# First image's q/k projection moved to direct fp32 matmuls, with the q/k weight split rebuilt on GpSimd and the start-up waits on TensorE rearranged

A Trainium2 kernel in raw Bass, reviewed for correctness before it was run.

## The reference

~~~python
import numpy as np
import jax
import jax.numpy as jnp
def _softmax(x, axis=-1):
    return jax.nn.softmax(x, axis=axis)
def _gelu(x):
    return jax.nn.gelu(x, approximate=True)
def _silu(x):
    return jax.nn.silu(x)
def _sigmoid(x):
    return jax.nn.sigmoid(x)
def _layernorm(x, axis=-1, eps=1e-05):
    m = jnp.mean(x, axis=axis, keepdims=True)
    v = jnp.var(x, axis=axis, keepdims=True)
    return (x - m) / jnp.sqrt(v + eps)
def _scatter_add(tgt, idx, src, axis=0):
    return tgt.at[idx].add(src)
def _segment_sum(src, seg, n):
    return jax.ops.segment_sum(src, seg, n)
kernel_name = 'mk_conv_seq_d1_conv_nchw512_r2_c1aab3'
def setup_inputs(seed: int=0):
    np.random.seed(seed)
    _w = jnp.asarray
    def _rec_inputs():
        import jax
        import jax.numpy as jnp
        _gk = jax.random.key(seed)
        x = 7.22e-05 + 1 * jax.random.normal(jax.random.fold_in(_gk, 1), (4, 256, 32, 32), jnp.float32)
        return x
    x = _rec_inputs()
    def _L0_conv_setup():
        import jax, jax.numpy as jnp
        import numpy as np
        C = 256
        CQK = C // 8
        key = jax.random.key(seed)
        ks = jax.random.split(key, 7)
        s = 0.02
        x = jax.random.normal(ks[0], (4, C, 32, 32), dtype=jnp.float32)
        Wq = jax.random.normal(ks[1], (CQK, C), dtype=jnp.float32) * s
        bq = jnp.zeros((CQK,), dtype=jnp.float32)
        Wk = jax.random.normal(ks[2], (CQK, C), dtype=jnp.float32) * s
        bk = jnp.zeros((CQK,), dtype=jnp.float32)
        Wv = jax.random.normal(ks[3], (C, C), dtype=jnp.float32) * s
        bv = jnp.zeros((C,), dtype=jnp.float32)
        return {'x': x, 'Wq': Wq, 'bq': bq, 'Wk': Wk, 'bk': bk, 'Wv': Wv, 'bv': bv}
    _L0_conv_all = _L0_conv_setup()
    _L0_conv_in = {k: v for k, v in _L0_conv_all.items() if k in ('Wq', 'bq', 'Wk', 'bk', 'Wv', 'bv')}
    del _L0_conv_all
    return {'x': x, 'L0_conv_Wq': _L0_conv_in['Wq'], 'L0_conv_bq': _L0_conv_in['bq'], 'L0_conv_Wk': _L0_conv_in['Wk'], 'L0_conv_bk': _L0_conv_in['bk'], 'L0_conv_Wv': _L0_conv_in['Wv'], 'L0_conv_bv': _L0_conv_in['bv']}
def reference(x, L0_conv_Wq, L0_conv_bq, L0_conv_Wk, L0_conv_bk, L0_conv_Wv, L0_conv_bv):
    import jax
    import jax.numpy as jnp
    def _L0_conv_ref(x, Wq, bq, Wk, bk, Wv, bv):
        import jax, jax.numpy as jnp
        import numpy as np
        C = 256
        CQK = C // 8
        B, Cc, W, H = x.shape
        N = W * H
        xf = x.reshape(B, Cc, N)
        q = jnp.einsum('oc,bcn->bon', Wq, xf) + bq[None, :, None]
        k = jnp.einsum('oc,bcn->bon', Wk, xf) + bk[None, :, None]
        v = jnp.einsum('oc,bcn->bon', Wv, xf) + bv[None, :, None]
        scores = jnp.einsum('bqi,bqj->bij', q, k)
        attn = jax.nn.softmax(scores, axis=-1)
        out = jnp.einsum('bcj,bij->bci', v, attn)
        return out.reshape(B, Cc, W, H) + x
    def _gn(v, G=32, eps=1e-05):
        B_, C_, H_, W_ = v.shape
        g = v.reshape(B_, G, C_ // G, H_, W_)
        m = jnp.mean(g, axis=(2, 3, 4), keepdims=True)
        s = jnp.var(g, axis=(2, 3, 4), keepdims=True)
        return ((g - m) / jnp.sqrt(s + eps)).reshape(v.shape)
    def _ln_c(v, eps=1e-06):
        m = jnp.mean(v, axis=1, keepdims=True)
        s = jnp.var(v, axis=1, keepdims=True)
        return (v - m) / jnp.sqrt(s + eps)
    def _ln_t(v, eps=1e-05):
        m = jnp.mean(v, axis=-1, keepdims=True)
        s = jnp.var(v, axis=-1, keepdims=True)
        return (v - m) / jnp.sqrt(s + eps)
    def _to_tokens(v):
        B_, C_, H_, W_ = v.shape
        return v.reshape(B_, C_, H_ * W_).transpose(0, 2, 1)
    def _from_tokens(t, like):
        B_, C_, H_, W_ = like.shape
        return t.transpose(0, 2, 1).reshape(B_, C_, H_, W_)
    x = _L0_conv_ref(x, L0_conv_Wq, L0_conv_bq, L0_conv_Wk, L0_conv_bk, L0_conv_Wv, L0_conv_bv)
    return x
_drawn_inputs = setup_inputs
def setup_inputs(seed=0):
    import zlib
    import numpy as np
    out = dict(_drawn_inputs(seed))
    spreads = {'L0_conv_bq': (0.0, 0.8), 'L0_conv_bk': (0.0, 0.8), 'L0_conv_bv': (0.0, 0.1)}
    factors = {'L0_conv_Wq': 4.268, 'L0_conv_Wk': 4.042, 'L0_conv_Wv': 3.241}
    for name, (base, spread) in spreads.items():
        noise = np.random.default_rng([zlib.crc32(name.encode()), seed]).standard_normal(out[name].shape)
        drawn = base * np.exp(spread * noise) if base else spread * noise
        out[name] = jnp.asarray(drawn.astype(out[name].dtype))
    for name, factor in factors.items():
        out[name] = (out[name] * factor).astype(out[name].dtype)
    return out
~~~

## The kernel before

This version passed the check below.

Parts that the change does not touch are left out, as marked.

~~~python
from contextlib import ExitStack
import concourse.bass as bass
from concourse import mybir
def nonlocal_attention(nc, x, small, wv_t, out):
    fp32 = mybir.dt.float32
    fp32r = mybir.dt.float32r
    ALU = mybir.AluOpType
    ACT = mybir.ActivationFunctionType
    AX = mybir.AxisListType
    P = 128
    BATCH, C, N = x.shape
    CQK = C // 8
    CT = C // P
    HALF = N // 2
    QUARTER = N // 4
    JT = N // P
    TH = JT // 2
    VT = HALF // C
    PER = 2 * JT
    TILES = BATCH * PER
    RING = 8
    AHEAD = 2
    SHIFT = 3 * CQK
    K_A = SHIFT
    K_B = SHIFT + 2
    DMA = 16
    HI, LO = 0, 1
    SQUARE = 32
# ... lines 29 to 32 left out
    S, QK, V = "scores", "project q, k", "project v"
    FRONT = {0: (S, 6, 0), 1: (S, 7, 0), 2: (QK, 0, 1), 3: (QK, 1, 1), 5: (V, 0, 1),
             6: (S, 0, 1), 7: (S, 1, 1), 8: (S, 2, 1), 9: (S, 3, 1), 11: (S, 4, 1),
             13: (S, 5, 1), 15: (V, 1, 1)}
    SLOT = {item[:2]: (n + 1) % 2 for n, item in enumerate(FRONT.values())}
    FIRST_FRONT = FRONT | {0: (S, 5, 0), 1: (S, 6, 0), 2: (S, 7, 0), 3: (QK, 0, 1), 4: (QK, 1, 1)}
    CUT_X = (8, 11, 12, 13)
    SPLIT_X = {9: (0,), 12: (1,), 13: (2,), 14: (3,)}
    EARLY = {9: (11, 12), 10: (13, 14), 11: (15,), 12: (), 13: ()}
    BLOCK = PER - 4
    x_v = x.rearrange("b (t p) n -> b p t n", p=P)
    out_v = out.rearrange("b (t p) n -> b p t n", p=P)
    ctx = ExitStack()
    with ctx:
        def sb(name, shape, dt=fp32):
            return ctx.enter_context(nc.sbuf_tensor(name, shape, dt))
        def sem(name):
            return ctx.enter_context(nc.semaphore(name))
        x_sb = sb("x_sb", [P, BATCH, CT, N])
        x_hi = sb("x_hi", [P, 2, CT, N], fp32r)
        x_lo = sb("x_lo", [P, 2, CT, N], fp32r)
        small_sb = sb("small_sb", [P, CT * 2 * CQK + 2 + CT])
        bias = small_sb[:, CT * 2 * CQK:CT * 2 * CQK + 2]
        bv_sb = small_sb[:, CT * 2 * CQK + 2:CT * 2 * CQK + 2 + CT]
        wqk_hi = sb("wqk_hi", [P, CT, P], fp32r)
        wqk_lo = sb("wqk_lo", [P, CT, P], fp32r)
        wqk_pair = sb("wqk_pair", [P, CT, P], fp32r)
        qk_rest = sb("qk_rest", [P, N])
        wv = sb("wv", [P, CT, C])
        wv_hi = sb("wv_hi", [P, CT, C], fp32r)
        wv_lo = sb("wv_lo", [P, CT, C], fp32r)
        idle = sb("idle", [P, QUARTER], mybir.dt.bfloat16)
        eye = sb("eye", [P, P])
        eye_r = sb("eye_r", [P, P], fp32r)
        qk_parts = sb("qk_parts", [P, N], fp32r)
        q_a = sb("q_a", [P, N], fp32r)
        k_a = sb("k_a", [P, N], fp32r)
        q_b = sb("q_b", [P, N], fp32r)
        k_b = sb("k_b", [P, N], fp32r)
        v_hi = sb("v_hi", [P, 2, JT, C], fp32r)
        v_lo = sb("v_lo", [P, 2, JT, C], fp32r)
        dump = sb("dump", [P, 2, N])
        negmax = sb("negmax", [P, JT])
        rowsum = sb("rowsum", [P, JT])
        logsum = sb("logsum", [P, JT])
        shift = sb("shift", [P, JT])
        shift_parts = sb("shift_parts", [P, JT, SQUARE], fp32r)
        shift_rows = sb("shift_rows", [P, 2, P])
        inv = sb("inv", [P, TH])
        inv_all = sb("inv_all", [P, HALF])
        undivided = sb("undivided", [P, CT, HALF])
        inv_row = nc.dram_tensor("inv_row", [HALF], fp32, kind="Internal").ap()
        w_full = sb("w_full", [P, RING, HALF])
        w_hi = sb("w_hi", [P, RING, HALF], fp32r)
        w_lo = sb("w_lo", [P, RING, HALF], fp32r)
        acc = ctx.enter_context(nc.psum_tensor("acc", [P, CT, HALF], fp32))
        st = ctx.enter_context(nc.psum_tensor("st", [P, 2, HALF], fp32))
        slot = [ctx.enter_context(nc.psum_tensor(f"slot{i}", [P, N], fp32)) for i in range(2)]
        x0_in = [sem(f"x0_in{c}") for c in range(CT)]
        x1_in = sem("x1_in")
        x_in = sem("x_in")
        small_in = sem("small_in")
        wv_in = sem("wv_in")
        idle_made = sem("idle_made")
        eye_made = sem("eye_made")
        eye_cut = sem("eye_cut")
        ones_put = sem("ones_put")
        wqk_cut = sem("wqk_cut")
        wqk_split = sem("wqk_split")
        pair_made = sem("pair_made")
        wv_cut = sem("wv_cut")
        wv_split = sem("wv_split")
        x0_cut = sem("x0_cut")
        x0_split = sem("x0_split")
        x1_cut = sem("x1_cut")
        x1_split = sem("x1_split")
        x_cut = sem("x_cut")
        x_split = sem("x_split")
        k_hi_put = sem("k_hi_put")
        k_lo_put = sem("k_lo_put")
        q_hi_put = sem("q_hi_put")
        q_lo_put = sem("q_lo_put")
        q_dup_put = sem("q_dup_put")
        q2_full_put = sem("q2_full_put")
        q2_hi_put = sem("q2_hi_put")
        q2_lo_put = sem("q2_lo_put")
        q2_dup_put = sem("q2_dup_put")
        qk_ready = sem("qk_ready")
        qk_cut_done = sem("qk_cut_done")
        qk_rested = sem("qk_rested")
# ... lines 123 to 170 left out
        Q_PARTS = (quarter(0), quarter(1), cols(1))
# ... lines 172 to 178 left out
        FIRST_HOME = {0: flat(acc), 1: slot[0][:, :], 2: flat(st), 3: flat(acc),
                      4: slot[1][:, :], 5: slot[0][:, :], 6: slot[1][:, :], 7: slot[0][:, :]}
        FIRST_V = (slot[1][:, cols(1)], slot[1][:, cols(0)], slot[0][:, cols(0)], slot[0][:, cols(1)])
# ... lines 182 to 185 left out
        LAST_PIECES = ((slice(0, QUARTER),), (slice(QUARTER, QUARTER + P), slice(QUARTER + P, HALF)))
# ... lines 187 to 192 left out
        def v_home(b, i):
            return FIRST_V[i] if b == 0 else slot[SLOT[V, i // 2]][:, cols(1 - i % 2)]
        def qk_home(b, h):
            return slot[SLOT[QK, h] if b else h][:, 0:HALF]
        def blocks(engine, dst, row, src_row, h, done):
            engine.dma_start(dst[row * CQK:(row + 1) * CQK, cols(h)].bitcast(fp32),
                             qk_parts[src_row * CQK:(src_row + 1) * CQK, cols(h)].bitcast(fp32)).then_inc(done, DMA)
        CUT_COUNT, SPLIT_COUNT = [], []
# ... lines 201 to 207 left out
        def wait_ring(engine, n):
            if n >= RING:
                engine.wait_ge(av_done, n - RING + 1)
        def send_rows(engine, b, h, parts=(HI, LO), done=None):
            engine.wait_ge(shift_turned, 2 * b + h)
            if b:
# ... lines 214 to 222 left out
        def _(sp):
            for c in range(CT):
                sp.dma_start(x_sb[:, 0, c, :], x_v[0, :, c, :]).then_inc(x0_in[c], DMA)
            sp.dma_start(wv[:, :, :], wv_t).then_inc(wv_in, DMA)
            sp.wait_ge(wv_in, DMA)
            sp.dma_start(x_sb[:, 1, :, :], x_v[1]).then_inc(x1_in, DMA)
            def first_stacks(b):
                sp.wait_ge(scores_ready, JT * b)
# ... lines 231 to 237 left out
                for h in range(2):
                    sp.wait_ge(qk_split, 2 * (b - 1) + h + 1)
                    blocks(sp, k_a, 1, 2, h, ka_in[h])
                    blocks(sp, q_a, 2, 3, h, qa_in[h])
            def second_stack(dst, src, h, done):
                sp.dma_start(dst[0:SHIFT, cols(h)].bitcast(fp32), src[0:SHIFT, cols(h)].bitcast(fp32)).then_inc(done, DMA)
            for h in range(2):
                sp.wait_ge(k_lo_put, h + 1)
# ... lines 246 to 253 left out
                second_stack(q_b, q_a, h, qb_in[h])
            sp.dma_start(x_sb[:, 2, :, :], x_v[2]).then_inc(x_in, DMA)
            sp.wait_ge(inv_ready, 1)
            sp.dma_start(inv_row.rearrange("(p t) -> p t", p=P), inv[:, :]).then_inc(inv_put, DMA)
            sp.wait_ge(x_in, DMA)
            sp.dma_start(x_sb[:, 3, :, :], x_v[3]).then_inc(x_in, DMA)
            sp.wait_ge(inv_put, DMA)
            sp.dma_start(inv_all[:, :], inv_row.rearrange("(o n) -> o n", o=1).broadcast_to([P, HALF])).then_inc(inv_in, DMA)
            def send(b, h):
                if b == 0 and h == 0:
                    sp.wait_ge(first_half_made, CT)
                sp.wait_ge(acc_read, 2 * (2 * b + h) + 2)
                sp.dma_start(out_v[b, :, :, cols(h)], x_sb[:, b, :, cols(h)]).then_inc(out_sent[h], DMA)
            for b in range(BATCH - 1):
                first_stacks(b + 1)
# ... lines 269 to 291 left out
            sp.wait_ge(acc_read, 4 * BATCH - 1)
            sp.dma_start(out_v[BATCH - 1, :, 0, cols(1)], x_sb[:, BATCH - 1, 0, cols(1)]).then_inc(out_sent[1], DMA)
            sp.wait_ge(acc_read, 4 * BATCH + 1)
            sp.dma_start(out_v[BATCH - 1, :, 1, N - QUARTER:N - P], x_sb[:, BATCH - 1, 1, N - QUARTER:N - P]).then_inc(out_sent[1], DMA)
            for h in range(2):
                sp.wait_ge(out_sent[h], DMA * (BATCH + h))
            sp.wait_ge(quarter_sent, 2 * DMA)
        @block.gpsimd
        def _(pool):
            nc.gpsimd.memset(eye[:, :], 0.0).then_inc(eye_made, 1)
            pool.wait_ge(eye_made, 1)
            nc.gpsimd.affine_select(out=eye[:, :], in_=eye[:, :], compare_op=ALU.not_equal, fill=1.0,
                                    base=0, pattern=[[-1, P]], channel_multiplier=1).then_inc(eye_made, 1)
            pool.wait_ge(eye_made, 2)
            nc.gpsimd.tensor_copy(eye_r[:, :], eye[:, :]).then_inc(eye_cut, 1)
            pool.wait_ge(eye_cut, 1)
            nc.gpsimd.memset(k_b[SHIFT:K_B, :].bitcast(fp32), 1.0).then_inc(ones_put, 1)
            pool.wait_ge(ones_put, 1)
            def put_q_dup(i):
# ... lines 311 to 313 left out
            def split_q2():
                full, hi = qk_rest[2 * CQK:3 * CQK, cols(1)], q_a[2 * CQK:3 * CQK, cols(1)]
                pool.wait_ge(q2_full_put, 1)
                nc.gpsimd.tensor_copy(hi, full).then_inc(q2_hi_put, 1)
                pool.wait_ge(q2_hi_put, 1)
                nc.gpsimd.tensor_copy(q_a[0:CQK, cols(1)], hi.bitcast(fp32)).then_inc(q2_dup_put, 1)
                pool.wait_ge(q2_dup_put, 1)
                nc.gpsimd.tensor_tensor(q_a[CQK:2 * CQK, cols(1)], full, hi.bitcast(fp32),
                                        ALU.subtract).then_inc(q2_lo_put, 1)
            def second_blocks(b, h):
                pool.wait_ge(scores_ready, JT * b)
                pool.wait_ge(kb_in[h], DMA * b)
                pool.wait_ge(qb_in[h], DMA * b)
                pool.wait_ge(qk_cut_done, 2 * (b - 1) + h + 1)
                blocks(pool, k_a, 2, 0, h, k_dup_in[h])
                blocks(pool, q_a, 1, 1, h, q_dup_in[h])
            def split_w(n):
                if not split_by_pool(n):
                    return
                pool.wait_ge(exp_done, n + 1)
                wait_w_cut(pool, n)
                wait_ring(pool, n)
                r = n % RING
                nc.gpsimd.tensor_tensor(w_lo[:, r, :], w_full[:, r, :],
                                        w_hi[:, r, :].bitcast(fp32), ALU.subtract).then_inc(w_split_pool, 1)
            def cut_x1(i):
                if i == 0:
                    pool.wait_ge(x1_in, DMA)
                nc.gpsimd.tensor_copy(x_hi[:, 1, :, quarter(i)], x_sb[:, 1, :, quarter(i)]).then_inc(x1_cut, 1)
            def split_x1(i):
                pool.wait_ge(x1_cut, i + 1)
                nc.gpsimd.tensor_tensor(x_lo[:, 1, :, quarter(i)], x_sb[:, 1, :, quarter(i)],
                                        x_hi[:, 1, :, quarter(i)].bitcast(fp32), ALU.subtract).then_inc(x1_split, 1)
            for half, (parts, made) in enumerate(((wqk_hi, wqk_cut), (wqk_lo, wqk_split))):
                pool.wait_ge(made, 1)
                nc.gpsimd.tensor_copy(
                    wqk_pair[:, :, half * 2 * CQK:(half + 1) * 2 * CQK].rearrange("p c (g r) -> p c g r", g=2),
                    parts[:, :, :].bitcast(fp32).rearrange("p c (g d r) -> p c g d r", g=2, d=2)[:, :, :, 0, :],
                ).then_inc(pair_made, 1)
            pool.wait_ge(pair_made, 2)
            pool.wait_ge(wv_cut, 1)
            nc.gpsimd.tensor_tensor(wv_lo[:, :, :], wv[:, :, :], wv_hi[:, :, :].bitcast(fp32),
                                    ALU.subtract).then_inc(wv_split, 1)
            pool.wait_ge(wv_split, 1)
            put_q_dup(0)
            pool.wait_ge(q_dup_put, 1)
            put_q_dup(1)
            pool.wait_ge(q_dup_put, 2)
            split_q2()
            pool.wait_ge(q2_lo_put, 1)
            cut_x1(0)
            split_x1(0)
            pool.wait_ge(x1_split, 1)
            cut_x1(1)
            split_x1(1)
            pool.wait_ge(x1_split, 2)
            pool.wait_ge(shift_ready, 1)
            cut_x1(2)
            split_x1(2)
            pool.wait_ge(x1_split, 3)
# ... lines 374 to 381 left out
            for n in range(TH, TILES):
                b, more = n // PER, n // PER + 1 < BATCH
                if n % PER == JT:
                    send_rows(pool, b, 1, (HI, LO) if more else (LO,))
                    if more:
                        for h in range(2):
# ... lines 388 to 408 left out
        def _(act):
            act.dma_start(small_sb[:, :], small).then_inc(small_in, DMA)
            act.preload_act_table_set("natural_log_exp_and_others")
            for i in range(4):
                c, part = piece(i)
                act.wait_ge(x0_in[c], DMA)
                nc.scalar.activation(x_hi[:, 0, c, part], x_sb[:, 0, c, part], ACT.Copy).then_inc(x0_cut, 1)
            def cut_qk(b, h):
                act.wait_ge(qk_ready, 2 * b + h + 1)
                act.wait_ge(qb_in[h], DMA * b)
                act.wait_ge(kb_in[h], DMA * b)
                nc.scalar.activation(qk_parts[0:2 * CQK, cols(h)], qk_home(b, h)[0:2 * CQK, :],
                                     ACT.Identity, bias=bias[0:2 * CQK, 1:2]).then_inc(qk_cut_done, 1)
            def sum_exp(b, t):
                act.wait_ge(negmax_ready, JT * b + t + 1)
                if b == 0 and t in (2, 3):
                    act.wait_ge(rowsum_ready, t - 1)
                nc.scalar.activation(dump[:, t % 2, :], s_home(b, t), ACT.Exp,
                                     bias=negmax[:, t:t + 1], accum_out=rowsum[:, t:t + 1]).then_inc(rowsum_ready, 1)
            def log_sums(b, h):
                act.wait_ge(rowsum_ready, JT * b + TH * h + TH)
# ... lines 430 to 434 left out
            def add_bias(c):
                act.wait_ge(x0_split, 4)
                nc.scalar.activation(x_sb[:, 0, c, cols(0)], x_sb[:, 0, c, cols(0)],
                                     ACT.Identity, bias=bv_sb[:, c:c + 1]).then_inc(x0_biased, 1)
            def first_cut_v(i):
                act.wait_ge(v_ready, i + 1)
# ... lines 441 to 463 left out
            def put_k_hi(h):
                act.wait_ge(qk_ready, h + 1)
                nc.scalar.activation(k_a[0:2 * CQK, cols(h)], qk_home(0, h)[0:2 * CQK, :],
                                     ACT.Identity, bias=bias[0:2 * CQK, 0:1]).then_inc(k_hi_put, 1)
            def put_q_hi():
                act.wait_ge(q_lo_put, 1)
                nc.scalar.activation(q_a[2 * CQK:3 * CQK, Q_PARTS[1]], q_home(1),
                                     ACT.Identity, bias=bias[2 * CQK:3 * CQK, 0:1]).then_inc(q_hi_put, 1)
            def put_q2_full():
                act.wait_ge(qk_ready, 2)
                nc.scalar.activation(qk_rest[2 * CQK:3 * CQK, cols(1)], q_home(2),
                                     ACT.Identity, bias=bias[2 * CQK:3 * CQK, 0:1]).then_inc(q2_full_put, 1)
            act.wait_ge(wv_in, DMA)
            nc.scalar.activation(wv_hi[:, :, :], wv[:, :, :], ACT.Copy).then_inc(wv_cut, 1)
            act.wait_ge(small_in, DMA)
            put_k_hi(0)
            put_k_hi(1)
# ... lines 481 to 500 left out
                    if what == S:
                        sum_exp(b + image, t)
                        if t % TH == TH - 1:
                            log_sums(b + image, t // TH)
                    what, k, image = front(b, s)
                    if what == QK:
                        cut_qk(b + 1, k)
                    if what == V:
                        for i in (2 * k, 2 * k + 1):
                            cut_v(b + 1, i)
            for b in range(BATCH):
                turn(b)
            act.wait_ge(acc_read, 4 * BATCH)
            act.dma_start(out_v[BATCH - 1, :, 1, quarter(2)], x_sb[:, BATCH - 1, 1, quarter(2)]).then_inc(quarter_sent, DMA)
            act.wait_ge(acc_read, 4 * BATCH + 2)
            act.dma_start(out_v[BATCH - 1, :, 1, N - P:N], x_sb[:, BATCH - 1, 1, N - P:N]).then_inc(quarter_sent, DMA)
        @block.vector
        def _(dve):
            nc.vector.memset(idle[:, :], 0.0).then_inc(idle_made, 1)
            nc.vector.memset(shift_parts[:, :, :].bitcast(fp32), 0.0).then_inc(zeros_put, 1)
            dve.wait_ge(small_in, DMA)
            def twice(w):
                return w[:, :, :].rearrange("p c (g d r) -> p (c g) d r", g=2, d=2)
            wqk = small_sb[:, 0:CT * 2 * CQK].rearrange("p (g o r) -> p g o r", o=1, r=CQK)
            wqk = wqk.broadcast_to([P, CT * 2, 2, CQK])
            nc.vector.tensor_copy(twice(wqk_hi), wqk).then_inc(wqk_cut, 1)
            dve.wait_ge(wqk_cut, 1)
            nc.vector.tensor_tensor(twice(wqk_lo), wqk, twice(wqk_hi).bitcast(fp32),
                                    ALU.subtract).then_inc(wqk_split, 1)
            for i in range(4):
                c, part = piece(i)
                dve.wait_ge(x0_cut, i + 1)
                nc.vector.tensor_tensor(x_lo[:, 0, c, part], x_sb[:, 0, c, part],
                                        x_hi[:, 0, c, part].bitcast(fp32), ALU.subtract).then_inc(x0_split, 1)
            def split_x(b, i):
                dve.wait_ge(x_cut, 4 * (b - 2) + i + 1)
                nc.vector.tensor_tensor(x_lo[:, b % 2, :, quarter(i)], x_sb[:, b, :, quarter(i)],
                                        x_hi[:, b % 2, :, quarter(i)].bitcast(fp32), ALU.subtract).then_inc(x_split, 1)
            def put_k_lo(h):
                dve.wait_ge(k_hi_put, h + 1)
                nc.vector.scalar_tensor_tensor(
                    out=k_a[2 * CQK:3 * CQK, cols(h)], in0=qk_home(0, h)[0:CQK, :], scalar=bias[0:CQK, 0:1],
                    in1=k_a[0:CQK, cols(h)].bitcast(fp32), op0=ALU.add, op1=ALU.subtract).then_inc(k_lo_put, 1)
            def put_q_lo(i):
                dve.wait_ge(q_hi_put, i + 1)
                nc.vector.scalar_tensor_tensor(
                    out=q_a[CQK:2 * CQK, Q_PARTS[i]], in0=q_home(i), scalar=bias[2 * CQK:3 * CQK, 0:1],
                    in1=q_a[2 * CQK:3 * CQK, Q_PARTS[i]].bitcast(fp32),
                    op0=ALU.add, op1=ALU.subtract).then_inc(q_lo_put, 1)
            def split_qk(b, h):
                dve.wait_ge(qk_cut_done, 2 * (b - 1) + h + 1)
                nc.vector.scalar_tensor_tensor(
                    out=qk_rest[2 * CQK:P, cols(h)], in0=qk_home(b, h)[0:2 * CQK, :],
                    scalar=bias[0:2 * CQK, 1:2], in1=qk_parts[0:2 * CQK, cols(h)].bitcast(fp32),
                    op0=ALU.add, op1=ALU.subtract).then_inc(qk_rested, 1)
            def add_rest(b, h):
                dve.wait_ge(qk_rested, 2 * (b - 1) + h + 1)
                nc.vector.tensor_tensor(qk_parts[2 * CQK:P, cols(h)], qk_home(b, h)[2 * CQK:P, :],
                                        qk_rest[2 * CQK:P, cols(h)], ALU.add).then_inc(qk_split, 1)
            def row_max(b, t):
                dve.wait_ge(scores_ready, JT * b + t + 1)
                nc.vector.tensor_reduce(out=negmax[:, t:t + 1], in_=s_home(b, t),
                                        op=ALU.max, axis=AX.X, negate=True).then_inc(negmax_ready, 1)
            def first_shifts():
                dve.wait_ge(zeros_put, 1)
                dve.wait_ge(negmax_ready, TH)
                nc.vector.tensor_copy(shift_parts[:, 0:TH, HI], negmax[:, 0:TH]).then_inc(shift_cut, 1)
                dve.wait_ge(shift_cut, 1)
                nc.vector.tensor_tensor(shift_parts[:, 0:TH, LO], negmax[:, 0:TH],
                                        shift_parts[:, 0:TH, HI].bitcast(fp32), ALU.subtract).then_inc(shift_ready, 1)
            def invert_sums():
                dve.wait_ge(rowsum_ready, TH)
                nc.vector.reciprocal(inv[:, :], rowsum[:, 0:TH]).then_inc(inv_ready, 1)
            def shifts(b, h):
                part = slice(TH * h, TH * h + TH)
# ... lines 576 to 578 left out
                nc.vector.tensor_tensor(shift[:, part], negmax[:, part], logsum[:, part],
                                        ALU.subtract).then_inc(shift_full, 1)
                dve.wait_ge(shift_full, 2 * b + h)
                nc.vector.tensor_copy(shift_parts[:, part, HI], shift[:, part]).then_inc(shift_cut, 1)
                dve.wait_ge(shift_cut, 2 * b + h + 1)
                nc.vector.tensor_tensor(shift_parts[:, part, LO], shift[:, part],
                                        shift_parts[:, part, HI].bitcast(fp32), ALU.subtract).then_inc(shift_ready, 1)
            def first_cut_v(i):
                dve.wait_ge(v_ready, i + 1)
# ... lines 588 to 595 left out
            def split_v(b, i):
# ... lines 597 to 600 left out
                nc.vector.tensor_tensor(v_lo[:, b % 2, VT * i:VT * i + VT, :],
                                        v_home(b, i).rearrange("p (j c) -> p j c", c=C),
                                        v_hi[:, b % 2, VT * i:VT * i + VT, :].bitcast(fp32), ALU.subtract).then_inc(v_split, 1)
            def cut_w(n):
                if cut_by_act(n):
# ... lines 606 to 608 left out
                wait_ring(dve, n)
                nc.vector.tensor_copy(w_hi[:, r, :], w_full[:, r, :]).then_inc(w_cut_dve, 1)
            def split_w(n):
                if split_by_pool(n):
# ... lines 613 to 617 left out
                nc.vector.tensor_tensor(w_lo[:, r, :], w_full[:, r, :],
                                        w_hi[:, r, :].bitcast(fp32), ALU.subtract).then_inc(w_split_dve, 1)
            def finish_last(i):
                if i == 0:
# ... lines 622 to 631 left out
            def finish(b, h, c):
# ... lines 633 to 641 left out
                if (b, h) == (0, 0):
                    nc.vector.tensor_copy(undivided[:, c, :], acc[:, c, :]).then_inc(acc_read, 1)
                    return
                nc.vector.scalar_tensor_tensor(out=x_sb[:, b, c, cols(h)], in0=last_half(0)[0][1] if last else acc[:, c, :],
                                               scalar=bv_sb[:, c:c + 1], in1=x_sb[:, b, c, cols(h)], op0=ALU.add, op1=ALU.add).then_inc(acc_read, 1)
            dve.wait_ge(qk_ready, 1)
            nc.vector.tensor_scalar(out=q_a[2 * CQK:3 * CQK, Q_PARTS[0]], in0=q_home(0),
# ... lines 649 to 716 left out
            for b in range(BATCH):
                turn(b)
        @block.tensor
        def _(pe):
            def group(dst, terms):
                for i, (lhs, rhs) in enumerate(terms):
                    last = nc.tensor.matmul(dst, lhs, rhs, start=(i == 0), stop=(i == len(terms) - 1))
                return last
            def project_qk(b, h):
                if b == 1:
                    pe.wait_ge(x1_split, 2 * h + 2)
                else:
                    pe.wait_ge(x_split, 4 * (b - 2) + 2 * h + 2)
                pe.wait_ge(rowsum_ready, JT * b - 1 + h)
                pe.wait_ge(pair_made, 2)
                def both_halves(c):
                    return nc.tensor.matmul(qk_home(b, h), wqk_pair[:, c, :], x_hi[:, b % 2, c, cols(h)],
                                            start=(c == 0), stop=(c == CT - 1))
                both_halves(0)
                for c in range(CT):
                    nc.tensor.matmul(qk_home(b, h)[0:2 * CQK, :], wqk_pair[:, c, 0:2 * CQK],
                                     x_lo[:, b % 2, c, cols(h)], start=False, stop=False)
                both_halves(CT - 1).then_inc(qk_ready, 1)
            def first_project_qk(i):
                c, part = piece(i)
                dst = qk_home(0, i % 2)
                if i == 0:
                    pe.wait_ge(wqk_cut, 1)
                pe.wait_ge(x0_cut, i + 1)
                nc.tensor.matmul(dst, wqk_hi[:, c, :], x_hi[:, 0, c, part], start=(c == 0), stop=False)
                if i == 0:
                    pe.wait_ge(wqk_split, 1)
                nc.tensor.matmul(dst, wqk_lo[:, c, :], x_hi[:, 0, c, part], start=False, stop=False)
                pe.wait_ge(x0_split, i + 1)
                last = nc.tensor.matmul(dst, wqk_hi[:, c, :], x_lo[:, 0, c, part], start=False, stop=(c == CT - 1))
                if c == CT - 1:
                    last.then_inc(qk_ready, 1)
            def pixels(b, t):
                if b == 0 and t < TH:
                    return q_a[0:K_A, t * P:(t + 1) * P]
                return q_a[0:K_A, cols(t // TH)].rearrange("p (n t) -> p t n", t=TH)[:, t % TH]
            def scores(b, t):
                if t == 0:
                    pe.wait_ge(qa_in[0], 2 * DMA * b)
                    pe.wait_ge(q_dup_in[0], DMA * b)
                    for h in range(2):
                        pe.wait_ge(ka_in[h], 2 * DMA * b)
                        pe.wait_ge(k_dup_in[h], DMA * b)
                if t == 1:
                    pe.wait_ge(v_split, 4 * b + 2)
                elif t == 7:
                    pe.wait_ge(v_split, 4 * b + 4)
                elif t:
                    pe.wait_ge(rowsum_ready, JT * b + t - (0 if t == 6 else 1))
                if t == TH:
                    pe.wait_ge(qa_in[1], 2 * DMA * b)
                    pe.wait_ge(q_dup_in[1], DMA * b)
                for h in range(2):
                    last = nc.tensor.matmul(s_home(b, t)[:, cols(h)], pixels(b, t),
                                            k_a[0:K_A, cols(h)], start=True, stop=True)
                last.then_inc(scores_ready, 1)
            def first_scores(t):
                if t == 1:
# ... lines 780 to 792 left out
                for h in range(2):
# ... lines 794 to 798 left out
                    last = nc.tensor.matmul(s_home(0, t)[:, cols(h)], pixels(0, t),
                                            k_a[0:K_A, cols(h)], start=True, stop=True)
                last.then_inc(scores_ready, 1)
            def v_tile(b, t):
                px = slice(t * P, (t + 1) * P)
# ... lines 804 to 816 left out
                if t % VT == VT - 1:
                    last.then_inc(v_ready, 1)
            def project_v(b, g):
                pe.wait_ge(rowsum_ready, JT * b + (5 if g else -1))
# ... lines 821 to 824 left out
            def first_rows():
# ... lines 826 to 828 left out
                for t in range(TH):
                    last = nc.tensor.matmul(st[0:2, 0, t * P:(t + 1) * P], shift_parts[:, t, 0:2],
                                            eye_r[:, :], start=True, stop=True)
                last.then_inc(row_ready, 1)
            def scores_t(n):
                b, h, j = n // PER, n % PER // JT, n % JT
# ... lines 835 to 855 left out
            def weigh_ready(b, h, j):
                if h == 0 and j % VT == 0:
                    pe.wait_ge(v_split, 4 * b + 1 + j // VT)
                wait_w_cut(pe, PER * b + JT * h + j)
            def weigh_high(b, h, j, c, dst, part):
                n = PER * b + JT * h + j
                if j == 0 and 0 < n < TILES - JT:
                    pe.wait_ge(acc_read, 2 * (2 * b + h) + c - 1)
                for v in (v_hi, v_lo):
                    nc.tensor.matmul(dst, v[:, b % 2, j, c * P:(c + 1) * P], w_hi[:, n % RING, part],
                                     start=(j == 0 and v is v_hi), stop=False)
            def weigh_low(b, h, j, c, dst, part):
                n = PER * b + JT * h + j
                wait_w_split(pe, n)
                return nc.tensor.matmul(dst, v_hi[:, b % 2, j, c * P:(c + 1) * P], w_lo[:, n % RING, part],
                                        start=False, stop=(j == JT - 1))
            def weigh_v(b, h, j):
# ... lines 873 to 875 left out
                for c in range(CT):
                    weigh_high(b, h, j, c, acc[:, c, :], whole)
                    if apart and c == 0:
                        last = weigh_low(b, h, j, c, acc[:, c, :], whole)
                        if j == JT - 1:
                            last.then_inc(acc0_ready, 1)
                for c in range(1 if apart else 0, CT):
                    last = weigh_low(b, h, j, c, acc[:, c, :], whole)
                last.then_inc(av_done, 1)
            def first_weigh_v():
                weigh_ready(0, 0, 0)
# ... lines 887 to 889 left out
                for c in range(CT):
                    last = weigh_low(0, 0, 0, c, acc[:, c, :], slice(0, HALF))
                last.then_inc(av_done, 1)
                scores_t(AHEAD)
            def weigh_last_half(j):
# ... lines 895 to 898 left out
                for c in range(CT):
                    for part, dst in last_half(c):
                        weigh_high(b, 1, j, c, dst, part)
                for c in range(CT):
                    for part, dst in last_half(c):
                        last = weigh_low(b, 1, j, c, dst, part)
                last.then_inc(av_done, 1)
            def weigh_last_block():
                b = BATCH - 1
                for c, i, ready in ((0, 0, acc0_ready), (1, 0, third_quarter_ready), (1, 1, None)):
                    part, dst = last_half(c)[i]
                    for j in range(BLOCK - JT, JT):
                        if c == 0:
                            weigh_ready(b, 1, j)
                        weigh_high(b, 1, j, c, dst, part)
                        last = weigh_low(b, 1, j, c, dst, part)
                        if ready is None:
                            last.then_inc(av_done, 1)
                    if ready is not None:
                        last.then_inc(ready, 1)
            def keep_busy(count, n, dst=st[:, 0, :]):
                for i in range(count):
                    nc.tensor.matmul(dst[:, 0:n], idle[:, 0:P], idle[:, 0:n], start=True, stop=True)
            pe.wait_ge(idle_made, 1)
            keep_busy(20, QUARTER)
            for i in range(4):
                first_project_qk(i)
            pe.wait_ge(wv_cut, 1)
            v_tile(0, 0)
            v_tile(0, 1)
            first_scores(0)
            first_scores(1)
            first_scores(2)
            pe.wait_ge(q2_full_put, 1)
            v_tile(0, 2)
            v_tile(0, 3)
            first_scores(3)
            pe.wait_ge(rowsum_ready, 2)
            v_tile(0, 4)
            v_tile(0, 5)
            pe.wait_ge(rowsum_ready, 3)
            first_rows()
            v_tile(0, 6)
            scores_t(0)
            scores_t(1)
            v_tile(0, 7)
# ... lines 945 to 964 left out
                        else:
                            first_scores(k)
                    elif what == QK:
                        project_qk(b + 1, k)
                    elif what == V:
                        project_v(b + 1, k)
            for b in range(BATCH):
                turn(b)
_OUT = (4, 256, 32, 32)
def kernel(x, L0_conv_Wq, L0_conv_bq, L0_conv_Wk, L0_conv_bk, L0_conv_Wv, L0_conv_bv):
    import numpy as np
    import concourse.bacc as bacc
    from concourse.bass_utils import run_bass_kernel_spmd
    x, wq, bq, wk, bk, wv, bv = (np.asarray(a) for a in (
        x, L0_conv_Wq, L0_conv_bq, L0_conv_Wk, L0_conv_bk, L0_conv_Wv, L0_conv_bv))
    images, channels = x.shape[:2]
    def by_partition(w):
        return np.concatenate(np.split(w.T, channels // 128), axis=1)
    arrays = {
        "x": np.ascontiguousarray(x.reshape(images, channels, -1)),
        "small": np.ascontiguousarray(np.concatenate([
            by_partition(np.concatenate([wk, wq], axis=0)),
            np.stack([np.concatenate([bk, bk, bq, bq]), np.concatenate([bk, bq, bk, bq])], axis=1),
            bv.reshape(-1, 128).T], axis=1)),
        "wv_t": np.ascontiguousarray(by_partition(wv)).reshape(128, -1, channels),
    }
    nc = bacc.Bacc("TRN2", target_bir_lowering=False, num_devices=1)
    args = [nc.dram_tensor(n, a.shape, mybir.dt.from_np(a.dtype), kind="ExternalInput").ap() for n, a in arrays.items()]
    out = nc.dram_tensor("out", arrays["x"].shape, mybir.dt.float32, kind="ExternalOutput").ap()
    nonlocal_attention(nc, *args, out)
    r = run_bass_kernel_spmd(nc, [arrays], core_ids=[0])
    return r.results[0]["out"].reshape(x.shape)
~~~

## The change

The first image's q and k projection now multiplies the raw fp32 weights in `small_sb` by the raw fp32 pixels in `x_sb`, so TensorE can start as soon as the DMAs land and need not wait for the high/low cuts. The host sends the weights already duplicated as `[wk, wk, wq, wq]`, which gives the same row layout in PSUM as before. GpSimd cuts `wqk_pair` straight from `small_sb` for the later images, so `wqk_hi`, `wqk_lo` and their semaphores go away. The warm-up run of idle matmuls is shortened because the projection begins earlier.

~~~diff
--- before.py
+++ after.py
@@ -50,13 +50,11 @@
             return ctx.enter_context(nc.semaphore(name))
         x_sb = sb("x_sb", [P, BATCH, CT, N])
         x_hi = sb("x_hi", [P, 2, CT, N], fp32r)
         x_lo = sb("x_lo", [P, 2, CT, N], fp32r)
-        small_sb = sb("small_sb", [P, CT * 2 * CQK + 2 + CT])
-        bias = small_sb[:, CT * 2 * CQK:CT * 2 * CQK + 2]
-        bv_sb = small_sb[:, CT * 2 * CQK + 2:CT * 2 * CQK + 2 + CT]
-        wqk_hi = sb("wqk_hi", [P, CT, P], fp32r)
-        wqk_lo = sb("wqk_lo", [P, CT, P], fp32r)
+        small_sb = sb("small_sb", [P, CT * P + 2 + CT])
+        bias = small_sb[:, CT * P:CT * P + 2]
+        bv_sb = small_sb[:, CT * P + 2:CT * P + 2 + CT]
         wqk_pair = sb("wqk_pair", [P, CT, P], fp32r)
         qk_rest = sb("qk_rest", [P, N])
         wv = sb("wv", [P, CT, C])
         wv_hi = sb("wv_hi", [P, CT, C], fp32r)
@@ -96,10 +94,8 @@
         idle_made = sem("idle_made")
         eye_made = sem("eye_made")
         eye_cut = sem("eye_cut")
         ones_put = sem("ones_put")
-        wqk_cut = sem("wqk_cut")
-        wqk_split = sem("wqk_split")
         pair_made = sem("pair_made")
         wv_cut = sem("wv_cut")
         wv_split = sem("wv_split")
         x0_cut = sem("x0_cut")
@@ -343,14 +339,15 @@
             def split_x1(i):
                 pool.wait_ge(x1_cut, i + 1)
                 nc.gpsimd.tensor_tensor(x_lo[:, 1, :, quarter(i)], x_sb[:, 1, :, quarter(i)],
                                         x_hi[:, 1, :, quarter(i)].bitcast(fp32), ALU.subtract).then_inc(x1_split, 1)
-            for half, (parts, made) in enumerate(((wqk_hi, wqk_cut), (wqk_lo, wqk_split))):
-                pool.wait_ge(made, 1)
-                nc.gpsimd.tensor_copy(
-                    wqk_pair[:, :, half * 2 * CQK:(half + 1) * 2 * CQK].rearrange("p c (g r) -> p c g r", g=2),
-                    parts[:, :, :].bitcast(fp32).rearrange("p c (g d r) -> p c g d r", g=2, d=2)[:, :, :, 0, :],
-                ).then_inc(pair_made, 1)
+            wqk = small_sb[:, 0:CT * P].rearrange("p (c g d r) -> p c g d r", c=CT, g=2, d=2)[:, :, :, 0, :]
+            def pair(half):
+                return wqk_pair[:, :, half * 2 * CQK:(half + 1) * 2 * CQK].rearrange("p c (g r) -> p c g r", g=2)
+            pool.wait_ge(small_in, DMA)
+            nc.gpsimd.tensor_copy(pair(HI), wqk).then_inc(pair_made, 1)
+            pool.wait_ge(pair_made, 1)
+            nc.gpsimd.tensor_tensor(pair(LO), wqk, pair(HI).bitcast(fp32), ALU.subtract).then_inc(pair_made, 1)
             pool.wait_ge(pair_made, 2)
             pool.wait_ge(wv_cut, 1)
             nc.gpsimd.tensor_tensor(wv_lo[:, :, :], wv[:, :, :], wv_hi[:, :, :].bitcast(fp32),
                                     ALU.subtract).then_inc(wv_split, 1)
@@ -518,16 +515,8 @@
         def _(dve):
             nc.vector.memset(idle[:, :], 0.0).then_inc(idle_made, 1)
             nc.vector.memset(shift_parts[:, :, :].bitcast(fp32), 0.0).then_inc(zeros_put, 1)
             dve.wait_ge(small_in, DMA)
-            def twice(w):
-                return w[:, :, :].rearrange("p c (g d r) -> p (c g) d r", g=2, d=2)
-            wqk = small_sb[:, 0:CT * 2 * CQK].rearrange("p (g o r) -> p g o r", o=1, r=CQK)
-            wqk = wqk.broadcast_to([P, CT * 2, 2, CQK])
-            nc.vector.tensor_copy(twice(wqk_hi), wqk).then_inc(wqk_cut, 1)
-            dve.wait_ge(wqk_cut, 1)
-            nc.vector.tensor_tensor(twice(wqk_lo), wqk, twice(wqk_hi).bitcast(fp32),
-                                    ALU.subtract).then_inc(wqk_split, 1)
             for i in range(4):
                 c, part = piece(i)
                 dve.wait_ge(x0_cut, i + 1)
                 nc.vector.tensor_tensor(x_lo[:, 0, c, part], x_sb[:, 0, c, part],
@@ -738,18 +727,11 @@
                                      x_lo[:, b % 2, c, cols(h)], start=False, stop=False)
                 both_halves(CT - 1).then_inc(qk_ready, 1)
             def first_project_qk(i):
                 c, part = piece(i)
-                dst = qk_home(0, i % 2)
-                if i == 0:
-                    pe.wait_ge(wqk_cut, 1)
-                pe.wait_ge(x0_cut, i + 1)
-                nc.tensor.matmul(dst, wqk_hi[:, c, :], x_hi[:, 0, c, part], start=(c == 0), stop=False)
-                if i == 0:
-                    pe.wait_ge(wqk_split, 1)
-                nc.tensor.matmul(dst, wqk_lo[:, c, :], x_hi[:, 0, c, part], start=False, stop=False)
-                pe.wait_ge(x0_split, i + 1)
-                last = nc.tensor.matmul(dst, wqk_hi[:, c, :], x_lo[:, 0, c, part], start=False, stop=(c == CT - 1))
+                pe.wait_ge(x0_in[c], DMA)
+                last = nc.tensor.matmul(qk_home(0, i % 2), small_sb[:, c * P:(c + 1) * P], x_sb[:, 0, c, part],
+                                        start=(c == 0), stop=(c == CT - 1))
                 if c == CT - 1:
                     last.then_inc(qk_ready, 1)
             def pixels(b, t):
                 if b == 0 and t < TH:
@@ -919,9 +901,10 @@
             def keep_busy(count, n, dst=st[:, 0, :]):
                 for i in range(count):
                     nc.tensor.matmul(dst[:, 0:n], idle[:, 0:P], idle[:, 0:n], start=True, stop=True)
             pe.wait_ge(idle_made, 1)
-            keep_busy(20, QUARTER)
+            keep_busy(16, QUARTER)
+            pe.wait_ge(small_in, DMA)
             for i in range(4):
                 first_project_qk(i)
             pe.wait_ge(wv_cut, 1)
             v_tile(0, 0)
@@ -982,9 +965,9 @@
         return np.concatenate(np.split(w.T, channels // 128), axis=1)
     arrays = {
         "x": np.ascontiguousarray(x.reshape(images, channels, -1)),
         "small": np.ascontiguousarray(np.concatenate([
-            by_partition(np.concatenate([wk, wq], axis=0)),
+            by_partition(np.concatenate([wk, wk, wq, wq], axis=0)),
             np.stack([np.concatenate([bk, bk, bq, bq]), np.concatenate([bk, bq, bk, bq])], axis=1),
             bv.reshape(-1, 128).T], axis=1)),
         "wv_t": np.ascontiguousarray(by_partition(wv)).reshape(128, -1, channels),
     }
~~~

## The check

The check is the build for the chip, then a run in the instruction-level simulator with its race detector on. The run must end, and the outputs must be finite and agree with the reference within bounds. The ways it can end:

A. it passes
B. a data race: two accesses to the same memory (SBUF, PSUM or DRAM) that nothing orders, a PSUM bank conflict among them
C. a semaphore race: a wait that different increments can meet, or an increment or clear that is not ordered with a wait and can change what the wait sees
D. deadlock or hang: instructions wait on each other for ever, whether the build finds the cycle, the simulator stops, or the run times out
E. NaN or inf turns up in an output or on the way
F. wrong values: finite, but they differ from the reference by more than the check allows
G. a read of memory that was never written or still holds another tile's data, or an access out of bounds
H. the build refuses the kernel: no space, an operand or instruction that the hardware rules do not allow, or a check of the builder such as low-precision accumulation
I. the chip stops the program with an error

## The review, before the run

**Least trusted: `x_lo[:, 0]` in `v_tile(0, 0)` and `v_tile(0, 1)`.** VectorE writes `x_lo[:, 0, c, part]` and signals `x0_split`. TensorE used to execute `pe.wait_ge(x0_split, i + 1)` for i = 0..3 before any v tile, so every v tile came after all four splits. That wait is gone, and so is `x0_cut`.

What TensorE now waits for before the first v tile:
- `idle_made` is a VectorE memset ahead of the splits, so it proves nothing about them.
- `small_in` and `x0_in[c]` are DMA semaphores.
- `wv_cut` comes from ScalarE, whose earlier work is the four `x0_cut` activations. In-order completion therefore covers `x_hi`, but ScalarE has not waited on any split at that point.
- `wv_split`, which TensorE must wait for before reading `wv_lo`, comes from GpSimd. GpSimd waits on `small_in`, `pair_made` and `wv_cut`, with no path to the splits.

No visible line orders VectorE's four `x_lo` writes before the first two v tiles. From `first_scores(0)` on, k and q low parts made by VectorE after the splits should give the order. The body of `v_tile` is left out, so a local `x0_split` wait could exist there. The old code did not need one, and the diff adds none beside `pe.wait_ge(wv_cut, 1)`. The simulated timing may still be benign, since fp32 matmuls are slow and `wv_split` is late, but an ordering-based detector would still report it.

**`x_sb[:, 0]`, new TensorE reads against `add_bias`.** `add_bias` rewrites `x_sb[:, 0, c, cols(0)]` after `act.wait_ge(x0_split, 4)`, which no longer concerns TensorE. ScalarE's program has `put_k_hi(1)`, with `qk_ready` at 2, before the place where `add_bias` can be called. `qk_ready` reaches 2 only at i = 3, after all four projection matmuls. Safe. The later VectorE `finish` writes come after the attention work.

**`small_sb`.** One DMA writes it. TensorE and GpSimd each gained `wait_ge(small_in, DMA)`; VectorE and ScalarE keep theirs. Nobody writes it afterwards. Safe.

**`wqk_pair`.** `pair(HI)` raises `pair_made` to 1. GpSimd waits for 1, subtracts into `pair(LO)` and raises it to 2. `project_qk` waits for 2. The two halves are columns 0:64 and 64:128. Both increments come from one engine in order. Safe.

**Layout.** `by_partition` of the 128-row stack gives [128, 256], and c selects columns c·128 to c·128+127 as wk, wk, wq, wq. The `(c g d r)` view with d = 0 takes wk and wq, matching the [P, 2, 2, 32] pair view. `bias` begins at 256 and `bv_sb` at 258; the width of 260 matches the host array. Safe.

**Matmul rules and PSUM.** Both operands are fp32, K = M = 128, N = 512, one bank. Each half starts at c = 0 and stops at c = 1, in a different slot for each half. The `v_tile(0, 0)` home is `slot[1][:, cols(1)]`, a different bank from the projection. Safe.

**Semaphore counts.** `qk_ready` still gets two increments for image 0, at i = 2 and i = 3. The removed semaphores have no waiter left in the visible code. `x0_cut` and `x0_split` still have their producers. No cycle is visible.

**Space and numerics.** Dropping two 1 KiB-per-partition tensors outweighs the 512 B growth. Direct fp32 should be at least as accurate as three split products.

Chances: A 36, B 52, C 1, D 2, E 2, F 2, G 3, H 2, I 0.

Forecast: B

## The result

The version failed with a data race.

~~~text
RaceCondition: Single-core race (core 0)
READ(x_lo) without proper synchronization with prior op WRITE(x_lo) which is DVE instruction #3, but this READ is only synchronized with DVE instructions through #1.
Prior Instruction I-827 : DVE TensorTensor wait:S[x0_cut]>=1 out=[dt.float32r@x_lo_set:[[4096, 128], [1, 512]]] in=[dt.float32@x_sb_set:[[8192, 128], [1, 512]], dt.float32@x_hi_set:[[4096, 128], [1, 512]]] op=AluOpType.subtract  update:S[x0_split]++1
Current Instruction I-1402 :  PE Matmult out=[dt.float32@slot1_set+512:[[1024, 128], [1, 256]]] in=[dt.float32r@wv_hi_set:[[512, 128], [1, 256]], dt.float32r@x_lo_set:[[4096, 128], [1, 128]]] start_tensor_calc=False stop_tensor_calc=False tile_size=(128, 128) tile_position=(0, 0) 
~~~

## The repair

A later version passed the same check. Against the failing version:

~~~diff
--- before.py
+++ after.py
@@ -901,28 +901,30 @@
             def keep_busy(count, n, dst=st[:, 0, :]):
                 for i in range(count):
                     nc.tensor.matmul(dst[:, 0:n], idle[:, 0:P], idle[:, 0:n], start=True, stop=True)
             pe.wait_ge(idle_made, 1)
             keep_busy(16, QUARTER)
             pe.wait_ge(small_in, DMA)
             for i in range(4):
                 first_project_qk(i)
             pe.wait_ge(wv_cut, 1)
+            pe.wait_ge(x0_split, 3)
             v_tile(0, 0)
             v_tile(0, 1)
             first_scores(0)
             first_scores(1)
             first_scores(2)
             pe.wait_ge(q2_full_put, 1)
             v_tile(0, 2)
             v_tile(0, 3)
             first_scores(3)
             pe.wait_ge(rowsum_ready, 2)
+            pe.wait_ge(x0_split, 4)
             v_tile(0, 4)
             v_tile(0, 5)
             pe.wait_ge(rowsum_ready, 3)
             first_rows()
             v_tile(0, 6)
             scores_t(0)
             scores_t(1)
             v_tile(0, 7)
             def turn(b):
~~~

## Which parts matter

Each of these was run through the same check:

- only the part of the repair at lines 910 to 910 (from `v_tile(0, 0)`) of the failing version: passed the check
- only the part of the repair at lines 920 to 920 (from `v_tile(0, 4)`) of the failing version: failed with a data race, as before

## Why

The fault is a wait that served more readers than the instruction beside it. Before the change, `first_project_qk` ran `pe.wait_ge(x0_split, i + 1)` for i = 0 to 3. This protected its own matmul on `x_lo`. Because TensorE takes its program in order, it also placed every later TensorE read of `x_lo[:, 0]` after VectorE's four splits.

The new projection reads only `small_sb` and `x_sb`, so the wait was removed. The v tiles still read `x_lo`, and nothing took its place.

The message can be counted out. VectorE's program begins with the memset of `idle` (#1) and the memset of `shift_parts` (#2). The split at i = 0 is therefore #3, which agrees with the printed `wait:S[x0_cut]>=1` and `update:S[x0_split]++1`.

The reader writes 256 columns at `slot1_set+512`. That is the start of `FIRST_V[0]`, `slot[1][:, cols(1)]`, with `VT` = 512 // 256 = 2. So it is `v_tile(0, 0)`, reading 128 pixels at the start of `x_lo` against `wv_hi`.

TensorE's earlier waits give no order with #3:
- `idle_made` comes from VectorE #1, which is the "only synchronized with DVE instructions through #1" of the message.
- `small_in` and `x0_in[c]` come from DMAs.
- `wv_cut` comes from ScalarE, which has waited on no split by then. It comes after ScalarE's `x0_cut` work, so `x_hi` is covered but `x_lo` is not.
- GpSimd's `wv_split`, which TensorE must wait for only before reading `wv_lo`, would give none either: it follows `small_in`, `pair_made` and `wv_cut`. None of these comes from an `x_lo` split. The GpSimd waits on VectorE's weight cuts that the change dropped gave no such order either, since those cuts stood before the splits in VectorE's program.

The line that repairs it is `pe.wait_ge(x0_split, 3)` before `v_tile(0, 0)`. Run alone, it passed. The body of `piece` is left out, but `qk_home(0, i % 2)`, `start=(c == 0)` and `stop=(c == CT - 1)` imply the order c0 half 0, c0 half 1, c1 half 0, c1 half 1. Tiles 0 to 3 use pixels 0 to 511, so they need the pieces at i = 0 and i = 2. One engine makes the increments in order, so a count of 3 means that both have landed. This is a real ordering of write before read and does not merely quiet the detector.

The second line, `pe.wait_ge(x0_split, 4)` before `v_tile(0, 4)`, is not needed for this check. Alone it failed with a data race as before, because it stands after the early tiles. Without it the kernel passed.

The printed code gives a reason: `pe.wait_ge(rowsum_ready, 2)` stands just before tile 4. `sum_exp` raises `rowsum_ready` after waiting on `negmax_ready`. VectorE's `row_max` raises `negmax_ready` later in its program than all four splits. The added wait states directly an order that was already implied.

The weight split on GpSimd, the `[wk, wk, wq, wq]` layout, the shorter warm-up and the fp32 matmuls are not themselves at fault: neither repair line touches them, and the repaired version passes with all of them.

The evidence does not settle whether on a chip the early read would in fact have come before the split in time. The detector reports a missing order; it does not report stale values.

## On a chip

It could do harm: the Trainium skill's architecture overview says that engines run independently and that unsynchronised access to the same memory is a real hazard, so the v tile could multiply old `x_lo` bytes and give a wrong v. Whether the chip's timing would ever let TensorE get ahead is not shown; in the code the split at i = 0 waits for `small_in` and the first ScalarE cut, while TensorE waits for `small_in` too and `wv_cut` comes after all four cuts.

## The review in hindsight

The review named the fault, the place and the letter. The deciding step was to ask what else the deleted wait had ordered: "TensorE used to execute `pe.wait_ge(x0_split, i + 1)` for i = 0..3 before any v tile". It then traced each remaining wait back to the engine that raises it.

Its remark that `idle_made` "proves nothing about them" is what the tool reports as synchronised only through #1. It allowed that the left-out body of `v_tile` might hold its own wait; the message shows that none covered this read.

It also held that from `first_scores(0)` on the order comes through other data. The run with only the first repair line is consistent with that, since the later tiles needed no wait of their own. No real flaw stands out.

## What to carry to other kernels

When a change deletes a semaphore wait because the instruction beside it no longer reads the buffer, list every later instruction on that engine that reads what the wait covered. An in-order engine carries one wait forward to all of them. For each such reader, trace the remaining waits back through the engines that raise them, and see whether any path leaves the writer's engine with the increment of the write itself or, for a compute write, of a later compute instruction or a drain (a trailing nop's increment is no completion signal); a signal raised earlier on that engine, as `idle_made` is here, gives no order. Here the first v tiles had no such path and needed their own wait, while a softmax chain already ordered tiles 4 to 7.
